# A change to a kernel

A Trainium2 kernel in raw Bass. Each change is traced through the code before it is run; then its result is given, and at the end why.

## The inputs

From the reference program:

~~~python
kernel_name = 'mk_conv_preact_d1_conv_nhwc512_r2_c3d0ce'
_drawn_inputs = setup_inputs
def setup_inputs(seed: int=0):
    np.random.seed(seed)
    _w = jnp.asarray
    def _rec_inputs():
        import jax
        import jax.numpy as jnp
        _gk = jax.random.key(seed)
        x = -0.0003957 + 1 * jax.random.normal(jax.random.fold_in(_gk, 1), (8, 56, 56, 256), jnp.float32)
        return x
    x = _rec_inputs()
    def _L0_conv_setup():
        import jax, jax.numpy as jnp
        import numpy as np
        DIM = 256
        HEADS = 8
        HEAD_DIM = DIM // HEADS
        N_WIN = 7
        TOPK = 4
        SCALE = DIM ** (-0.5)
        def _grid2seq(t, rs):
            B, C, H, W = t.shape
            rh, rw = (H // rs[0], W // rs[1])
            t = t.reshape(B, HEADS, HEAD_DIM, rh, rs[0], rw, rs[1])
            t = t.transpose(0, 1, 3, 5, 4, 6, 2)
            return (t.reshape(B, HEADS, rh * rw, rs[0] * rs[1], HEAD_DIM), rh, rw)
        def _seq2grid(t, rh, rw, rs):
            B, m, nreg, _, d = t.shape
            t = t.reshape(B, m, rh, rw, rs[0], rs[1], d)
            t = t.transpose(0, 1, 6, 2, 4, 3, 5)
            return t.reshape(B, m * d, rh * rs[0], rw * rs[1])
        key = jax.random.key(seed)
        ks = jax.random.split(key, 7)
        B, H, W = (8, 56, 56)
        x = jax.random.normal(ks[0], (B, H, W, DIM), dtype=jnp.float32)
        qkv_w = jax.random.normal(ks[1], (3 * DIM, DIM), dtype=jnp.float32) * DIM ** (-0.5)
        qkv_b = jnp.zeros((3 * DIM,), dtype=jnp.float32)
        lepe_w = jax.random.normal(ks[2], (DIM, 1, 3, 3), dtype=jnp.float32) * 0.1
        lepe_b = jnp.zeros((DIM,), dtype=jnp.float32)
        out_w = jax.random.normal(ks[3], (DIM, DIM), dtype=jnp.float32) * DIM ** (-0.5)
        out_b = jnp.zeros((DIM,), dtype=jnp.float32)
        return {'x': x, 'qkv_w': qkv_w, 'qkv_b': qkv_b, 'lepe_w': lepe_w, 'lepe_b': lepe_b, 'out_w': out_w, 'out_b': out_b}
    _L0_conv_all = _L0_conv_setup()
    _L0_conv_in = {k: v for k, v in _L0_conv_all.items() if k in ('qkv_w', 'qkv_b', 'lepe_w', 'lepe_b', 'out_w', 'out_b')}
    del _L0_conv_all
    return {'x': x, 'L0_conv_qkv_w': _L0_conv_in['qkv_w'], 'L0_conv_qkv_b': _L0_conv_in['qkv_b'], 'L0_conv_lepe_w': _L0_conv_in['lepe_w'], 'L0_conv_lepe_b': _L0_conv_in['lepe_b'], 'L0_conv_out_w': _L0_conv_in['out_w'], 'L0_conv_out_b': _L0_conv_in['out_b']}
def setup_inputs(seed=0):
    import zlib
    import numpy as np
    out = dict(_drawn_inputs(seed))
    spreads = {'L0_conv_qkv_b': (0.0, 0.1), 'L0_conv_lepe_b': (0.0, 0.1), 'L0_conv_out_b': (0.0, 0.1)}
    factors = {}
    for name, (base, spread) in spreads.items():
        noise = np.random.default_rng([zlib.crc32(name.encode()), seed]).standard_normal(out[name].shape)
        drawn = base * np.exp(spread * noise) if base else spread * noise
        out[name] = jnp.asarray(drawn.astype(out[name].dtype))
    for name, factor in factors.items():
        out[name] = (out[name] * factor).astype(out[name].dtype)
    return out
~~~

## The kernel

This version passes the check below. Parts that the changes do not touch are left out, as marked.

~~~python
from contextlib import ExitStack
import concourse.bass as bass
from concourse import mybir
F32 = mybir.dt.float32
U32 = mybir.dt.uint32
I32 = mybir.dt.int32
ALU = mybir.AluOpType
ACT = mybir.ActivationFunctionType
AX = mybir.AxisListType
P = 128
NB, H, W, C = 8, 56, 56, 256
HEADS, HD = 8, 32
NWIN, TOPK = 7, 4
RS = H // NWIN
RT = RS * RS
NREG = NWIN * NWIN
ROW = RS * W
TOK = H * W
KC = C // P
HG = P // HD
KEYS = TOPK * RT
CH = KEYS // P
TT = 2 * W
NT = ROW // TT
PADW = W + 2
GROUP = C // 32
EPS = 1e-5
SCALE = C ** -0.5
TAPS = 9
EARLY_TAPS = 3
LATE = KC * (TAPS - EARLY_TAPS)
X_TILES = KC * NWIN
X_AHEAD = 8
IN_A = 6
LAST = NWIN - 1
STEPS = (1, 1, 0, 1, 1, 1, 1)
STEPS_OF_LAST = (1, 1, 1, 0, 1, 1, 1)
IDX_BITS = 6
BY_DMA = (0, 1, 3)
BY_POOL = 2
SLOTS = 3
ALL = NB * NREG
ROWS = NB * NWIN
def attention_kernel(nc, x, w_qkv, w_out, b_qkv, b_out, w_tap, b_tap, ident_d, group_d, out):
# ... lines 45 to 47 left out
    with ExitStack() as ctx:
        def sb(name, shape, dt=F32):
            return ctx.enter_context(nc.sbuf_tensor(name, shape, dt))
        def sem(name):
            return ctx.enter_context(nc.semaphore(name))
        wqkv = sb("wqkv", [P, KC, 3 * C])
        wout = sb("wout", [P, KC, C])
# ... lines 55 to 59 left out
        ident = sb("ident", [P, P])
# ... lines 61 to 64 left out
        xn = sb("xn", [P, KC, TOK])
# ... lines 66 to 68 left out
        q_row = sb("q_row", [P, 2, KC, NWIN, RT])
        o_row = sb("o_row", [P, 2, KC, ROW])
        resid = sb("resid", [TT, 2, NT, C])
        probs = sb("probs", [P, 2, HG, KEYS])
        v_row = probs[:, 0, :, :].rearrange("p a b -> p (a b)")[:, 0:KC * ROW].rearrange("p (k t) -> p k t", k=KC)
        probs_t = sb("probs_t", [P, 2, 2 * CH * P])
        k_sel = sb("k_sel", [P, SLOTS, KC, KEYS])
        v_sel = sb("v_sel", [P, SLOTS, CH, C])
        tap_products = [probs_t[:, :, 0:ROW], o_row[:, 0, :, :]]
        neg_max = sb("neg_max", [P, 2, HG])
        denom = sb("denom", [P, 2, HG])
        rdenom = sb("rdenom", [P, 2, HG])
# ... lines 81 to 84 left out
        rstd = sb("rstd", [P, KC])
        neg_half = sb("neg_half", [P, KC])
        shift = sb("shift", [P, KC])
        x_sum = probs[:, 1, 1, 0:KC * NREG].rearrange("p (k r) -> p k r", k=KC)
        qk_mean = probs[:, 1, 0, 0:2 * KC * NREG].rearrange("p (m r) -> p m r", m=2 * KC)
        affinity = probs[0:NREG, 1, 2, 0:NREG]
        top = sb("top", [NREG, 8])
        top_idx = sb("top_idx", [NREG, 8], U32)
        packed_idx = sb("packed_idx", [NREG, TOPK], I32)
        idx_row = sb("idx_row", [1, NREG], I32)
        s_bank = ctx.enter_context(nc.psum_tensor("s_bank", [P, HG, 512], F32))
        bank = [s_bank[:, i, :] for i in range(HG)]
        bank += [ctx.enter_context(nc.psum_tensor(f"bank{i}", [P, 512], F32)) for i in range(HG, 8)]
# ... lines 98 to 115 left out
        taps_done, taps_added, lepe_begun, lepe_step = map(
            sem, ("taps_done", "taps_added", "lepe_begun", "lepe_step"))
        q_proj, q_evac_act, q_evac_dve = sem("q_proj"), sem("q_evac_act"), sem("q_evac_dve")
        scores_done, max_done, exp_done, inv_done, scaled_dve, scaled_pool = map(
            sem, ("scores_done", "max_done", "exp_done", "inv_done", "scaled_dve", "scaled_pool"))
        probs_turned, probs_t_evac, attn_done, o_row_done, out_proj, out_evac = map(
            sem, ("probs_turned", "probs_t_evac", "attn_done", "o_row_done", "out_proj", "out_evac"))
        def by_region(flat):
            return flat.rearrange("p (g r c) -> p r g c", g=NWIN, r=RS)
        def by_image(flat):
            return flat.rearrange("p (r g c) -> p r g c", r=RS, g=NWIN)
        def lepe_row(k, rr):
            return lepe[:, k, rr * ROW:(rr + 1) * ROW].rearrange("p (r c) -> p r c", c=W)
        def tap_input(t, k, rr):
            return v_pad[:, k, rr * RS + t // 3:rr * RS + t // 3 + RS, t % 3:t % 3 + W]
        N_WEIGHTS = 8
        def chosen(eng, r):
            word = eng.value_load(idx_row[0:1, r % NREG:r % NREG + 1])
            return [nc.s_assert_within((word >> (IDX_BITS * j)) & (2 ** IDX_BITS - 1), 0, NREG - 1,
                                       skip_runtime_bounds_check_because="max_index gives one of the 49 regions")
                    for j in range(TOPK)]
        block = ctx.enter_context(nc.Block())
        @block.sync
        def _(sp):
            sp.dma_start(x_in, x_img[0]).then_inc(x_in_done, 16)
            sp.dma_start(ident[:], ident_d).then_inc(weights_in, 16)
            sp.dma_start(group[:], group_d).then_inc(weights_in, 16)
            sp.dma_start(wqkv[:], w_qkv.rearrange("(k p) o -> p k o", p=P)).then_inc(weights_in, 16)
            sp.dma_start(bqkv[:], b_qkv).then_inc(weights_in, 16)
            sp.dma_start(taps[:], w_tap).then_inc(weights_in, 16)
# ... lines 146 to 148 left out
            def store_row(g):
                sp.wait_ge(out_evac, 2 * g + 2)
                sp.dma_start(out_rows[g], resid[:, g % 2, :, :]).then_inc(out_stored[g % 2], 16)
            def load_resid(g):
                if g >= 2:
                    sp.wait_ge(out_stored[g % 2], 16 * (g // 2))
                sp.dma_start(resid[:, g % 2, :, :], x_rows[g]).then_inc(resid_in[g % 2], 16)
            def select_values(r):
                reg = chosen(sp, r)
                if r >= SLOTS:
                    sp.wait_ge(attn_done, r - SLOTS + 1)
                for j in BY_DMA:
                    half = RT * (j % 2)
                    sp.dma_start(v_sel[half:half + RT, r % SLOTS, j // 2, :],
                                 v_tok[:, bass.ds(reg[j], 1), :]).then_inc(v_sel_in[r % SLOTS], 16)
# ... lines 164 to 188 left out
        def _(pool):
            pool.memset(neg_half[:], -0.5).then_inc(zeros_done, 1)
            def add_bias(g):
                pool.wait_ge(resid_in[g % 2], 16 * (g // 2 + 1))
                pool.tensor_tensor(resid[:, g % 2, :, :], resid[:, g % 2, :, :],
                                   bout[:, :].unsqueeze(1).to_broadcast([TT, NT, C]),
                                   ALU.add).then_inc(resid_ready, 1)
            def gather_keys(r, reg):
                if r >= SLOTS:
                    pool.wait_ge(scores_done, 2 * (r - SLOTS + 1))
                for j in range(TOPK):
                    last = pool.tensor_copy(k_sel[:, r % SLOTS, :, RT * j:RT * (j + 1)],
                                            k_all[:, :, bass.ds(reg[j] * RT, RT)])
                last.then_inc(k_sel_done, 1)
            def gather_values(r, reg):
                if r >= SLOTS:
                    pool.wait_ge(attn_done, r - SLOTS + 1)
                pool.tensor_copy(v_sel[0:RT, r % SLOTS, 1, :],
                                 v_tok[:, bass.ds(reg[BY_POOL], 1), :].rearrange("p n c -> p (n c)")
                                 ).then_inc(v_sel_done, 1)
            def scale_probs(r, u):
                pool.wait_ge(inv_done, 2 * r + u // 2 + 1)
                pool.tensor_scalar(probs[:, r % 2, u, :], probs[:, r % 2, u, :], rdenom[:, r % 2, u:u + 1], None,
                                   ALU.mult).then_inc(scaled_pool, 1)
            def multiply_taps(g, rr):
                pool.wait_ge(pad_evac, g + (1 if rr == LAST else 2))
                if g:
                    pool.wait_ge(lepe_begun, g)
                for t, k in ((2, 0), (2, 1), (1, 1)):
                    last = pool.tensor_tensor(tap_products[t - 1][:, k, :].rearrange("p (r c) -> p r c", c=W),
                                              tap_input(t, k, rr),
                                              taps[:, k, t:t + 1].unsqueeze(2).to_broadcast([P, RS, W]), ALU.mult)
                last.then_inc(taps_added, 1)
            def add_taps(g, rr):
                row = lepe[:, :, rr * ROW:(rr + 1) * ROW]
                pool.wait_ge(taps_done, g + 1)
                pool.wait_ge(taps_added, 2 * g + 1)
                pool.tensor_tensor(row, row, tap_products[0], ALU.add).then_inc(taps_added, 1)
                pool.wait_ge(taps_added, 2 * (g + 1))
                pool.tensor_tensor(row, row, tap_products[1], ALU.add).then_inc(lepe_begun, 1)
            pool.wait_ge(weights_in, 16 * N_WEIGHTS)
            pool.wait_ge(zeros_done, 1)
            for b in range(NB):
# ... lines 232 to 251 left out
                gather_values(first, reg[first])
                for r in range(first, first + NREG):
                    end = first + NREG
                    scale_probs(r, 1)
                    if r + 1 < end:
                        gather_values(r + 1, reg[r + 1])
                    scale_probs(r, 3)
                    if r + SLOTS < end:
                        reg[r + SLOTS] = chosen(pool, r + SLOTS)
                        gather_keys(r + SLOTS, reg[r + SLOTS])
# ... lines 262 to 264 left out
        def _(act):
            act.wait_ge(weights_in, 16 * N_WEIGHTS)
            act.wait_ge(setup_done, 1)
            def normalize(rr):
                for k in range(KC):
                    act.activation(xn[:, k, rr * ROW:(rr + 1) * ROW], xn[:, k, rr * ROW:(rr + 1) * ROW], ACT.Identity,
                                   bias=shift[:, k:k + 1], scale=rstd[:, k:k + 1]).then_inc(row_normed, 1)
            def multiply_taps(g, rr):
                act.wait_ge(pad_evac, g + (1 if rr == LAST else 2))
                if g:
                    act.wait_ge(lepe_begun, g)
                for k in range(KC):
                    act.activation(lepe_row(k, rr), tap_input(0, k, rr), ACT.Identity,
                                   bias=btap[:, k:k + 1], scale=taps[:, k, 0:1])
                act.activation(tap_products[0][:, 0, :].rearrange("p (r c) -> p r c", c=W),
                               tap_input(1, 0, rr), ACT.Copy, scale=taps[:, 0, 1:2]).then_inc(taps_done, 1)
            def qkv_row(b, rr):
# ... lines 282 to 284 left out
                for k in range(KC):
                    act.wait_ge(v_proj, KC * g + k + 1)
                    act.activation(by_region(v_row[:, k, :]), by_image(bank[2 + k][:, 0:ROW]), ACT.Identity,
                                   bias=bqkv[:, 2 * KC + k:2 * KC + k + 1]).then_inc(v_evac, 1)
                    ins = act.activation(v_pad[:, k, rr * RS + 1:rr * RS + 1 + RS, 1:1 + W],
                                         bank[2 + k][:, 0:ROW].rearrange("p (r c) -> p r c", c=W), ACT.Identity,
                                         bias=bqkv[:, 2 * KC + k:2 * KC + k + 1])
                ins.then_inc(pad_evac, 1)
                if rr < LAST:
                    normalize(rr + 1)
                for k in range(KC):
                    act.wait_ge(k_proj, KC * g + k + 1)
                    act.activation(by_region(k_all[:, k, rr * ROW:(rr + 1) * ROW]), by_image(bank[k][:, 0:ROW]),
                                   ACT.Identity, bias=bqkv[:, KC + k:KC + k + 1]).then_inc(k_evac, 1)
                if rr:
                    multiply_taps(g - 1, rr - 1)
                for m in (2, 3):
                    act.wait_ge(v_turned, 4 * g + m + 1)
                    n = min(2, NWIN - 2 * m)
                    act.copy(v_tok[:, rr * NWIN + 2 * m:rr * NWIN + 2 * m + n, :],
                             bank[4 + m][0:RT, 0:n * C].rearrange("p (n c) -> p n c", n=n)).then_inc(v_tok_evac, 1)
            def q_evac(g):
                act.wait_ge(q_proj, KC * g + 1)
                act.activation(q_row[:, g % 2, 0, :, :].rearrange("p g (r c) -> p r g c", r=RS),
                               by_image(bank[7][:, 0:ROW]), ACT.Identity,
                               bias=bq_scaled[:, 0:1], scale=SCALE).then_inc(q_evac_act, 1)
            def exp(r, u):
                act.wait_ge(max_done, 2 * r + u // 2 + 1)
                if r >= 2 and u == 0:
                    act.wait_ge(probs_turned, 2 * (r - 1))
                act.activation(probs[:, r % 2, u, :], bank[u][:, 0:KEYS], ACT.Exp, bias=neg_max[:, r % 2, u:u + 1],
                               accum_out=denom[:, r % 2, u:u + 1]).then_inc(exp_done, 1)
            def probs_t_out(r, hf):
                act.wait_ge(probs_turned, 2 * r + hf + 1)
                if r and hf == 0:
                    act.wait_ge(attn_done, r)
                act.copy(probs_t[:, hf, :], bank[4 + hf][:, :]).then_inc(probs_t_evac, 1)
            def x_out(b):
                for n in range(X_TILES):
                    t, k = divmod(n, KC)
                    act.wait_ge(x_turned, X_TILES * b + n + 1)
                    act.copy(xn[:, k, ROW * t:ROW * (t + 1)], bank[n % 4][:, 0:ROW]).then_inc(x_evac, 1)
            x_out(0)
            for b in range(NB):
                act.wait_ge(scale_ready, b + 1)
                act.wait_ge(pad_clear, 2 * (b + 1))
                normalize(0)
                for rr in range(NWIN):
                    qkv_row(b, rr)
                act.wait_ge(means_proj, b + 1)
                for m in range(2 * KC):
                    act.activation(qk_mean[:, m, :], bank[0][:, NREG * m:NREG * (m + 1)], ACT.Identity,
                                   bias=bqkv[:, m:m + 1], scale=1.0 / RT).then_inc(means_evac, 1)
                multiply_taps(b * NWIN + LAST, LAST)
                q_evac(b * NWIN)
                first, end = b * NREG, (b + 1) * NREG
                for u in range(HG):
                    exp(first, u)
                for r in range(first, end):
                    if r + 1 < end:
                        exp(r + 1, 0)
                        exp(r + 1, 1)
                    probs_t_out(r, 0)
                    if r + 1 < end:
                        exp(r + 1, 2)
                        exp(r + 1, 3)
                    if r % NWIN == 4 and r // NWIN % NWIN < LAST:
                        q_evac(r // NWIN + 1)
                    probs_t_out(r, 1)
                if b + 1 < NB:
                    x_out(b + 1)
        @block.vector
        def _(dve):
            own = [0]
            def settle(ins):
                own[0] += 1
                ins.then_inc(dve_self, 1)
                dve.wait_ge(dve_self, own[0])
            dve.wait_ge(weights_in, 16 * N_WEIGHTS)
            dve.tensor_scalar(bq_scaled[:], bqkv[:, 0:KC], SCALE, None, ALU.mult).then_inc(setup_done, 1)
            lepe_count = [0]
            lepe_at = {}
            def late_taps(b, rr, start, stop):
                for i in range(start, stop):
                    t, k = EARLY_TAPS + i // KC, i % KC
                    if i == 0:
                        dve.wait_ge(lepe_begun, b * NWIN + rr + 1)
                    if i >= KC:
                        dve.wait_ge(lepe_step, lepe_at[b, rr, k])
                    ins = dve.scalar_tensor_tensor(lepe_row(k, rr), tap_input(t, k, rr), taps[:, k, t:t + 1],
                                                   lepe_row(k, rr), ALU.mult, ALU.add)
                    if i == LATE - 1:
                        ins.then_inc(lepe_done, 1)
                    else:
                        lepe_count[0] += 1
                        lepe_at[b, rr, k] = lepe_count[0]
                        ins.then_inc(lepe_step, 1)
            def v_tok_out(b, rr):
                for m in range(2):
                    dve.wait_ge(v_turned, 4 * (b * NWIN + rr) + m + 1)
                    dve.tensor_copy(v_tok[:, rr * NWIN + 2 * m:rr * NWIN + 2 * m + 2, :],
                                    bank[4 + m][0:RT, :].rearrange("p (n c) -> p n c", n=2)).then_inc(v_tok_evac_dve, 1)
            def sums_row(b, rr):
                dve.wait_ge(row_normed, KC * (b * NWIN + rr + 1))
                for k in range(KC):
                    ins = dve.tensor_reduce(
                        x_sum[:, k, rr * NWIN:(rr + 1) * NWIN],
                        xn[:, k, rr * ROW:(rr + 1) * ROW].rearrange("p (r g c) -> p g r c", r=RS, g=NWIN), AX.XY, ALU.add)
                ins.then_inc(region_sums, 1)
            def q_evac(g):
                dve.wait_ge(q_proj, KC * g + 2)
                dve.tensor_scalar(q_row[:, g % 2, 1, :, :].rearrange("p g (r c) -> p r g c", r=RS),
                                  by_image(bank[7][:, 0:ROW]), SCALE,
                                  bq_scaled[:, 1:2], ALU.mult, ALU.add).then_inc(q_evac_dve, 1)
            def out_half(g, m):
                if m == 0:
                    dve.wait_ge(resid_ready, g + 1)
                dve.wait_ge(out_proj, 2 * g + m + 1)
                dve.tensor_tensor(resid[:, g % 2, 2 * m:2 * m + 2, :],
                                  bank[7][0:TT, :].rearrange("p (j c) -> p j c", j=2),
                                  resid[:, g % 2, 2 * m:2 * m + 2, :], ALU.add).then_inc(out_evac, 1)
            def maximum(r, hf):
                dve.wait_ge(scores_done, 2 * r + hf + 1)
                dve.tensor_reduce(neg_max[:, r % 2, 2 * hf:2 * hf + 2], s_bank[:, 2 * hf:2 * hf + 2, 0:KEYS],
                                  AX.X, ALU.max, negate=True).then_inc(max_done, 1)
            def invert(r, hf):
                dve.wait_ge(exp_done, HG * r + 2 * hf + 2)
                dve.reciprocal(rdenom[:, r % 2, 2 * hf:2 * hf + 2],
                               denom[:, r % 2, 2 * hf:2 * hf + 2]).then_inc(inv_done, 1)
            def scale_probs(r, u):
                dve.wait_ge(inv_done, 2 * r + u // 2 + 1)
                dve.tensor_scalar(probs[:, r % 2, u, :], probs[:, r % 2, u, :], rdenom[:, r % 2, u:u + 1], None,
                                  ALU.mult).then_inc(scaled_dve, 1)
            def take_region(r):
                g, rc = divmod(r, NWIN)
                rr = g % NWIN
                dve.wait_ge(attn_done, r + 1)
                cols = slice(RS * rc, RS * (rc + 1))
                dve.tensor_tensor(o_row[:, g % 2, :, :].rearrange("p k (r c) -> p k r c", c=W)[:, :, :, cols],
                                  bank[6][:, 0:KC * RT].rearrange("p (k r c) -> p k r c", k=KC, r=RS),
                                  lepe[:, :, rr * ROW:(rr + 1) * ROW].rearrange("p k (r c) -> p k r c", c=W)[:, :, :, cols],
                                  ALU.add).then_inc(o_row_done, 1)
            def x_stats(b, tiles):
                for n in tiles:
                    t, k = divmod(n, KC)
                    dve.wait_ge(x_evac, X_TILES * b + n + 1)
                    ins = dve.bn_stats(stats[:, k, t, :], xn[:, k, ROW * t:ROW * (t + 1)])
                    if n == X_TILES - 1:
                        ins.then_inc(stats_done, 1)
            def beside(b, rr, rc):
                if rr < LAST - 1:
                    late_taps(b, rr + 1, IN_A + sum(STEPS[:rc]), IN_A + sum(STEPS[:rc + 1]))
                if rr == 1:
                    late_taps(b, LAST, sum(STEPS_OF_LAST[:rc]), sum(STEPS_OF_LAST[:rc + 1]))
                if rr == LAST - 1:
                    late_taps(b, LAST, IN_A + sum(STEPS[:rc]), IN_A + sum(STEPS[:rc + 1]))
            def image(b):
                dve.wait_ge(stats_done, b + 1)
                for k in range(KC):
                    last = dve.bn_aggr(mv[:, k, :], stats[:, k, :, :])
                last.then_inc(mean_done, 1)
                dve.wait_ge(mean_taken, b + 1)
                settle(dve.tensor_tensor(dev[:], mv[:, :, 0], bank[4][:, 0:KC], ALU.subtract))
# ... lines 448 to 470 left out
                for j in range(TOPK - 2, -1, -1):
# ... lines 472 to 476 left out
                    else:
                        ins.then_inc(top_done, 1)
                late_taps(b, LAST - 1, 0, IN_A)
                q_evac(b * NWIN)
# ... lines 481 to 483 left out
                for r in range(first, end):
                    g, rc = divmod(r, NWIN)
                    rr = g % NWIN
                    invert(r, 0)
                    scale_probs(r, 0)
                    if r + 1 < end:
                        maximum(r + 1, 0)
                    invert(r, 1)
                    scale_probs(r, 2)
                    if r + 1 < end:
                        maximum(r + 1, 1)
                    if r > first:
                        take_region(r - 1)
                    if rr and rc in (2, 3):
                        out_half(g - 1, rc - 2)
                    if rr < LAST and rc == 5:
                        q_evac(g + 1)
                    beside(b, rr, rc)
                if b + 1 < NB:
                    x_stats(b + 1, range(X_AHEAD))
                take_region(end - 1)
                if b + 1 < NB:
                    x_stats(b + 1, range(X_AHEAD, X_TILES))
                for m in range(2):
# ... lines 508 to 512 left out
        def _(pe):
            pe.wait_ge(weights_in, 16 * N_WEIGHTS)
            def project(dst, col, rr, done):
                for k in range(KC):
                    last = pe.matmul(dst[:, 0:ROW], wqkv[:, k, col:col + P], xn[:, k, rr * ROW:(rr + 1) * ROW],
                                     start=(k == 0), stop=(k == KC - 1))
                last.then_inc(done, 1)
            def project_q(g, rr, k):
                if k:
                    pe.wait_ge(q_evac_act, g + 1)
                elif g:
                    pe.wait_ge(q_evac_dve, g)
                    if rr > 1:
                        pe.wait_ge(out_evac, 2 * (g - 1))
                    else:
                        pe.wait_ge(out_evac, 2 * (g - rr))
                project(bank[7], P * k, rr, q_proj)
            def out_half(g, m):
                if m == 0:
                    pe.wait_ge(o_row_done, NWIN * (g + 1))
                    pe.wait_ge(q_evac_dve, min(g + 2, (g // NWIN + 1) * NWIN) if g % NWIN == LAST else g + 1)
                else:
                    pe.wait_ge(out_evac, 2 * g + m)
                for j in (2 * m, 2 * m + 1):
                    for k in range(KC):
                        last = pe.matmul(bank[7][0:TT, C * (j % 2):C * (j % 2 + 1)],
                                         o_row[:, g % 2, k, TT * j:TT * (j + 1)], wout[:, k, :],
                                         start=(k == 0), stop=(k == KC - 1))
                last.then_inc(out_proj, 1)
            def scores(r, hf):
                g, rc = divmod(r, NWIN)
                if hf == 0:
                    pe.wait_ge(k_sel_done, r + 1)
                    if rc == 0:
                        pe.wait_ge(q_evac_act, g + 1)
                        pe.wait_ge(q_evac_dve, g + 1)
                if r:
                    pe.wait_ge(exp_done, HG * (r - 1) + 2 * hf + 2)
                for u in (2 * hf, 2 * hf + 1):
                    s = slice(HD * u, HD * (u + 1))
                    for k in range(KC):
                        last = pe.matmul(bank[u][RT * k:RT * (k + 1), 0:KEYS], q_row[s, g % 2, k, rc, :],
                                         k_sel[s, r % SLOTS, k, :], start=True, stop=True)
                last.then_inc(scores_done, 1)
            def turn_probs(r, hf):
                if r:
                    pe.wait_ge(probs_t_evac, 2 * (r - 1) + hf + 1)
                for u in (2 * hf, 2 * hf + 1):
                    if u % 2:
                        pe.wait_ge(scaled_pool, 2 * r + u // 2 + 1)
                    else:
                        pe.wait_ge(scaled_dve, 2 * r + u // 2 + 1)
                    for c in range(CH):
                        at = P * (CH * (u % 2) + c)
                        t = pe.transpose(bank[4 + hf][:, at:at + P], probs[:, r % 2, u, P * c:P * (c + 1)], ident[:])
                t.then_inc(probs_turned, 1)
            def attend(r):
                pe.wait_ge(v_sel_in[r % SLOTS], 16 * len(BY_DMA) * (r // SLOTS + 1))
                pe.wait_ge(v_sel_done, r + 1)
                if r:
                    pe.wait_ge(o_row_done, r)
                pe.wait_ge(probs_t_evac, 2 * r + 2)
                for k in range(KC):
                    for c in range(CH):
                        for u in range(HG):
                            head = HG * k + u
                            at = P * (CH * (u % 2) + c) + RT * k
                            last = pe.matmul(bank[6][HD * u:HD * (u + 1), RT * k:RT * (k + 1)],
                                             v_sel[:, r % SLOTS, c, HD * head:HD * (head + 1)],
                                             probs_t[:, u // 2, at:at + RT],
                                             start=(c == 0), stop=(c == CH - 1))
                last.then_inc(attn_done, 1)
            def turn_x(b, tiles):
                for n in tiles:
                    t, k = divmod(n, KC)
                    if n == 0:
                        pe.wait_ge(x_in_done, 16 * (b + 1))
                    if n >= 4:
                        pe.wait_ge(x_evac, X_TILES * b + n - 3)
                    elif b and n == 0:
                        pe.wait_ge(exp_done, HG * b * NREG)
                    for j in range(NT):
                        last = pe.transpose(bank[n % 4][:, TT * j:TT * (j + 1)],
                                            x_in[:, NT * t + j, P * k:P * (k + 1)], ident[0:TT, 0:TT])
                    last.then_inc(x_turned, 1)
            def image(b):
                pe.wait_ge(mean_done, b + 1)
                if b:
                    pe.wait_ge(probs_t_evac, 2 * b * NREG)
                pe.matmul(bank[4][:, 0:KC], group[:], mv[:, :, 0], start=True, stop=True).then_inc(mean_taken, 1)
                pe.wait_ge(var_done, b + 1)
# ... lines 604 to 606 left out
                for rr in range(NWIN):
# ... lines 608 to 621 left out
                    if b and rr == 0:
                        pe.wait_ge(out_evac, 2 * g)
                    for reg in range(NWIN):
                        for k in range(KC):
# ... lines 626 to 628 left out
                        if reg % 2 or reg == LAST:
                            last.then_inc(v_turned, 1)
                pe.wait_ge(region_sums, NWIN * (b + 1))
                pe.wait_ge(k_evac, X_TILES * (b + 1))
                for m in range(2 * KC):
                    for k in range(KC):
                        last = pe.matmul(bank[0][:, NREG * m:NREG * (m + 1)], wqkv[:, k, P * m:P * (m + 1)],
                                         x_sum[:, k, :], start=(k == 0), stop=(k == KC - 1))
                last.then_inc(means_proj, 1)
                pe.wait_ge(v_tok_evac, 2 * NWIN * (b + 1))
                pe.wait_ge(v_tok_evac_dve, 2 * NWIN * (b + 1))
                project_q(b * NWIN, 0, 0)
                pe.wait_ge(means_evac, 2 * KC * (b + 1))
                for k in range(KC):
                    last = pe.matmul(bank[6][0:NREG, 0:NREG], qk_mean[:, k, :], qk_mean[:, KC + k, :],
                                     start=(k == 0), stop=(k == KC - 1))
                last.then_inc(affinity_done, 1)
                project_q(b * NWIN, 0, 1)
                first, end = b * NREG, (b + 1) * NREG
                pe.wait_ge(top_done, b + 1)
                scores(first, 0)
                scores(first, 1)
                for r in range(first, end):
                    g, rc = divmod(r, NWIN)
                    rr = g % NWIN
                    if r + 1 < end:
                        scores(r + 1, 0)
                    turn_probs(r, 0)
                    if rr and rc in (2, 3):
                        out_half(g - 1, rc - 2)
                    if rr < LAST and rc in (4, 5):
                        project_q(g + 1, rr + 1, rc - 4)
                    if r + 1 < end:
                        scores(r + 1, 1)
                    if r > first:
                        attend(r - 1)
                    turn_probs(r, 1)
                if b + 1 < NB:
                    turn_x(b + 1, range(X_AHEAD))
                attend(end - 1)
                if b + 1 < NB:
                    turn_x(b + 1, range(X_AHEAD, X_TILES))
                for m in range(2):
                    out_half(b * NWIN + LAST, m)
            turn_x(0, range(X_TILES))
            for b in range(NB):
                image(b)
def kernel(x, L0_conv_qkv_w, L0_conv_qkv_b, L0_conv_lepe_w, L0_conv_lepe_b, L0_conv_out_w, L0_conv_out_b):
# ... lines 677 to 679 left out
    def chunked(a):
        a = np.asarray(a)
        return np.ascontiguousarray(np.moveaxis(a.reshape(-1, P, *a.shape[1:]), 0, 1))
# ... lines 683 to 694 left out
    args = [nc.dram_tensor(f"{n}_dram", list(a.shape), F32, kind="ExternalInput").ap() for n, a in arrays.items()]
    out = nc.dram_tensor("out_dram", [NB * NWIN, ROW, C], F32, kind="ExternalOutput").ap()
# ... lines 697 to 700 left out
~~~

## The check

Each version is built for the chip and then run in the instruction-level simulator with its race detector on. The run must end, and the outputs must be finite and agree with the reference within bounds. A version can fail by a data race, a semaphore race, a deadlock, NaN or inf, wrong values, a read of memory that it has not written, or a refusal by the build. The simulator fills memory that was never written with NaN and refuses most reads of bytes that still belong to an earlier tile. The race detector takes semaphore waits and drains, with what follows from them, as order. Queue order serves between TensorE's matmuls and transposes, except in the row-tile case below; on another engine it does not order a compute instruction's write after an earlier compute instruction's read, whatever the distance. It also counts as data races, when nothing orders them, two engines on one PSUM bank and 32-partition quadrant, reads included; two matmuls from different row tiles of one tiling mode into one bank and quadrant; and two Pool instructions in which different Q7 cores both read or both write the same 16 partitions, the cores being counted from each operand's start partition. A wait on an engine's compute instruction covers its earlier compute instructions. Most reads of SBUF or PSUM bytes last written under another tensor's name are refused, padding included.

## Change 1, to the kernel above

~~~diff
--- before.py
+++ after.py
@@ -69,8 +69,9 @@
         q_row = sb("q_row", [P, 2, KC, NWIN, RT])
         o_row = sb("o_row", [P, 2, KC, ROW])
         resid = sb("resid", [TT, 2, NT, C])
-        probs = sb("probs", [P, 2, HG, KEYS])
-        v_row = probs[:, 0, :, :].rearrange("p a b -> p (a b)")[:, 0:KC * ROW].rearrange("p (k t) -> p k t", k=KC)
+        probs = sb("probs", [P, HG, KEYS])
+        v_row = probs[:, :, :].rearrange("p a b -> p (a b)")[:, 0:KC * ROW].rearrange("p (k t) -> p k t", k=KC)
+        o_tok = sb("o_tok", [P, 2, HG, HD])
         probs_t = sb("probs_t", [P, 2, 2 * CH * P])
         k_sel = sb("k_sel", [P, SLOTS, KC, KEYS])
         v_sel = sb("v_sel", [P, SLOTS, CH, C])
@@ -85,9 +86,9 @@
         rstd = sb("rstd", [P, KC])
         neg_half = sb("neg_half", [P, KC])
         shift = sb("shift", [P, KC])
-        x_sum = probs[:, 1, 1, 0:KC * NREG].rearrange("p (k r) -> p k r", k=KC)
-        qk_mean = probs[:, 1, 0, 0:2 * KC * NREG].rearrange("p (m r) -> p m r", m=2 * KC)
-        affinity = probs[0:NREG, 1, 2, 0:NREG]
+        x_sum = sb("x_sum", [P, KC, NREG])
+        qk_mean = sb("qk_mean", [P, 2 * KC, NREG])
+        affinity = sb("affinity", [NREG, NREG])[:, :]
         top = sb("top", [NREG, 8])
         top_idx = sb("top_idx", [NREG, 8], U32)
         packed_idx = sb("packed_idx", [NREG, TOPK], I32)
@@ -116,8 +117,8 @@
         taps_done, taps_added, lepe_begun, lepe_step = map(
             sem, ("taps_done", "taps_added", "lepe_begun", "lepe_step"))
         q_proj, q_evac_act, q_evac_dve = sem("q_proj"), sem("q_evac_act"), sem("q_evac_dve")
-        scores_done, max_done, exp_done, inv_done, scaled_dve, scaled_pool = map(
-            sem, ("scores_done", "max_done", "exp_done", "inv_done", "scaled_dve", "scaled_pool"))
+        scores_done, max_done, exp_done, inv_done, o_normed, o_turned = map(
+            sem, ("scores_done", "max_done", "exp_done", "inv_done", "o_normed", "o_turned"))
         probs_turned, probs_t_evac, attn_done, o_row_done, out_proj, out_evac = map(
             sem, ("probs_turned", "probs_t_evac", "attn_done", "o_row_done", "out_proj", "out_evac"))
         def by_region(flat):
@@ -206,10 +207,6 @@
                 pool.tensor_copy(v_sel[0:RT, r % SLOTS, 1, :],
                                  v_tok[:, bass.ds(reg[BY_POOL], 1), :].rearrange("p n c -> p (n c)")
                                  ).then_inc(v_sel_done, 1)
-            def scale_probs(r, u):
-                pool.wait_ge(inv_done, 2 * r + u // 2 + 1)
-                pool.tensor_scalar(probs[:, r % 2, u, :], probs[:, r % 2, u, :], rdenom[:, r % 2, u:u + 1], None,
-                                   ALU.mult).then_inc(scaled_pool, 1)
             def multiply_taps(g, rr):
                 pool.wait_ge(pad_evac, g + (1 if rr == LAST else 2))
                 if g:
@@ -252,10 +249,8 @@
                 gather_values(first, reg[first])
                 for r in range(first, first + NREG):
                     end = first + NREG
-                    scale_probs(r, 1)
                     if r + 1 < end:
                         gather_values(r + 1, reg[r + 1])
-                    scale_probs(r, 3)
                     if r + SLOTS < end:
                         reg[r + SLOTS] = chosen(pool, r + SLOTS)
                         gather_keys(r + SLOTS, reg[r + SLOTS])
@@ -310,12 +305,16 @@
                                bias=bq_scaled[:, 0:1], scale=SCALE).then_inc(q_evac_act, 1)
             def exp(r, u):
                 act.wait_ge(max_done, 2 * r + u // 2 + 1)
-                if r >= 2 and u == 0:
-                    act.wait_ge(probs_turned, 2 * (r - 1))
-                act.activation(probs[:, r % 2, u, :], bank[u][:, 0:KEYS], ACT.Exp, bias=neg_max[:, r % 2, u:u + 1],
+                if r:
+                    act.wait_ge(probs_turned, 2 * (r - 1) + u // 2 + 1)
+                if r >= 2:
+                    act.wait_ge(inv_done, r - 1)
+                act.activation(probs[:, u, :], bank[u][:, 0:KEYS], ACT.Exp, bias=neg_max[:, r % 2, u:u + 1],
                                accum_out=denom[:, r % 2, u:u + 1]).then_inc(exp_done, 1)
             def probs_t_out(r, hf):
                 act.wait_ge(probs_turned, 2 * r + hf + 1)
+                if r % NREG == 0 and hf == 0:
+                    act.wait_ge(lepe_begun, NWIN * (r // NREG + 1))
                 if r and hf == 0:
                     act.wait_ge(attn_done, r)
                 act.copy(probs_t[:, hf, :], bank[4 + hf][:, :]).then_inc(probs_t_evac, 1)
@@ -341,16 +340,17 @@
                 for u in range(HG):
                     exp(first, u)
                 for r in range(first, end):
+                    g, rc = divmod(r, NWIN)
+                    probs_t_out(r, 0)
                     if r + 1 < end:
                         exp(r + 1, 0)
                         exp(r + 1, 1)
-                    probs_t_out(r, 0)
+                    probs_t_out(r, 1)
                     if r + 1 < end:
                         exp(r + 1, 2)
                         exp(r + 1, 3)
-                    if r % NWIN == 4 and r // NWIN % NWIN < LAST:
-                        q_evac(r // NWIN + 1)
-                    probs_t_out(r, 1)
+                    if rc == 1 and g % NWIN < LAST:
+                        q_evac(g + 1)
                 if b + 1 < NB:
                     x_out(b + 1)
         @block.vector
@@ -407,21 +407,24 @@
                 dve.wait_ge(scores_done, 2 * r + hf + 1)
                 dve.tensor_reduce(neg_max[:, r % 2, 2 * hf:2 * hf + 2], s_bank[:, 2 * hf:2 * hf + 2, 0:KEYS],
                                   AX.X, ALU.max, negate=True).then_inc(max_done, 1)
-            def invert(r, hf):
-                dve.wait_ge(exp_done, HG * r + 2 * hf + 2)
-                dve.reciprocal(rdenom[:, r % 2, 2 * hf:2 * hf + 2],
-                               denom[:, r % 2, 2 * hf:2 * hf + 2]).then_inc(inv_done, 1)
-            def scale_probs(r, u):
-                dve.wait_ge(inv_done, 2 * r + u // 2 + 1)
-                dve.tensor_scalar(probs[:, r % 2, u, :], probs[:, r % 2, u, :], rdenom[:, r % 2, u:u + 1], None,
-                                  ALU.mult).then_inc(scaled_dve, 1)
+            def invert(r):
+                dve.wait_ge(exp_done, HG * (r + 1))
+                dve.reciprocal(rdenom[:, r % 2, :], denom[:, r % 2, :]).then_inc(inv_done, 1)
+            def normalize_o(r):
+                dve.wait_ge(attn_done, r + 1)
+                dve.wait_ge(inv_done, r + 1)
+                dve.tensor_tensor(o_tok[:, r % 2, :, :], bank[6][:, 0:P].rearrange("p (u d) -> p u d", u=HG),
+                                  rdenom[:, r % 2, :].unsqueeze(2).to_broadcast([P, HG, HD]),
+                                  ALU.mult).then_inc(o_normed, 1)
             def take_region(r):
                 g, rc = divmod(r, NWIN)
                 rr = g % NWIN
-                dve.wait_ge(attn_done, r + 1)
+                dve.wait_ge(o_turned, r + 1)
+                if r % NREG == 0:
+                    dve.wait_ge(lepe_begun, NWIN * (r // NREG + 1))
                 cols = slice(RS * rc, RS * (rc + 1))
                 dve.tensor_tensor(o_row[:, g % 2, :, :].rearrange("p k (r c) -> p k r c", c=W)[:, :, :, cols],
-                                  bank[6][:, 0:KC * RT].rearrange("p (k r c) -> p k r c", k=KC, r=RS),
+                                  bank[6][:, P:2 * P].rearrange("p (k r c) -> p k r c", k=KC, r=RS),
                                   lepe[:, :, rr * ROW:(rr + 1) * ROW].rearrange("p k (r c) -> p k r c", c=W)[:, :, :, cols],
                                   ALU.add).then_inc(o_row_done, 1)
             def x_stats(b, tiles):
@@ -484,23 +487,23 @@
                 for r in range(first, end):
                     g, rc = divmod(r, NWIN)
                     rr = g % NWIN
-                    invert(r, 0)
-                    scale_probs(r, 0)
                     if r + 1 < end:
                         maximum(r + 1, 0)
-                    invert(r, 1)
-                    scale_probs(r, 2)
+                    if r > first:
+                        normalize_o(r - 1)
                     if r + 1 < end:
                         maximum(r + 1, 1)
+                    invert(r)
                     if r > first:
                         take_region(r - 1)
-                    if rr and rc in (2, 3):
-                        out_half(g - 1, rc - 2)
+                    if rr and rc in (2, 4):
+                        out_half(g - 1, rc // 2 - 1)
                     if rr < LAST and rc == 5:
                         q_evac(g + 1)
                     beside(b, rr, rc)
                 if b + 1 < NB:
                     x_stats(b + 1, range(X_AHEAD))
+                normalize_o(end - 1)
                 take_region(end - 1)
                 if b + 1 < NB:
                     x_stats(b + 1, range(X_AHEAD, X_TILES))
@@ -517,28 +520,38 @@
                     last = pe.matmul(dst[:, 0:ROW], wqkv[:, k, col:col + P], xn[:, k, rr * ROW:(rr + 1) * ROW],
                                      start=(k == 0), stop=(k == KC - 1))
                 last.then_inc(done, 1)
-            def project_q(g, rr, k):
-                if k:
-                    pe.wait_ge(q_evac_act, g + 1)
-                elif g:
-                    pe.wait_ge(q_evac_dve, g)
-                    if rr > 1:
-                        pe.wait_ge(out_evac, 2 * (g - 1))
+            def project_q(g, k, part):
+                rr = g % NWIN
+                if part == 0:
+                    if k:
+                        pe.wait_ge(q_evac_act, g + 1)
+                        if rr > 1:
+                            pe.wait_ge(out_evac, 2 * (g - 1))
+                    elif g:
+                        pe.wait_ge(q_evac_dve, g)
+                        if rr == 0:
+                            pe.wait_ge(out_evac, 2 * g)
+                ins = pe.matmul(bank[7][:, 0:ROW], wqkv[:, part, P * k:P * (k + 1)],
+                                xn[:, part, rr * ROW:(rr + 1) * ROW], start=(part == 0), stop=(part == KC - 1))
+                if part == KC - 1:
+                    ins.then_inc(q_proj, 1)
+            def project_out(g, j):
+                if j == 0:
+                    pe.wait_ge(o_row_done, NWIN * (g + 1))
+                    if g % NWIN < LAST - 1:
+                        pe.wait_ge(q_evac_act, g + 3)
+                    elif g % NWIN == LAST - 1:
+                        pe.wait_ge(q_evac_dve, g + 2)
                     else:
-                        pe.wait_ge(out_evac, 2 * (g - rr))
-                project(bank[7], P * k, rr, q_proj)
-            def out_half(g, m):
-                if m == 0:
-                    pe.wait_ge(o_row_done, NWIN * (g + 1))
-                    pe.wait_ge(q_evac_dve, min(g + 2, (g // NWIN + 1) * NWIN) if g % NWIN == LAST else g + 1)
-                else:
-                    pe.wait_ge(out_evac, 2 * g + m)
-                for j in (2 * m, 2 * m + 1):
-                    for k in range(KC):
-                        last = pe.matmul(bank[7][0:TT, C * (j % 2):C * (j % 2 + 1)],
-                                         o_row[:, g % 2, k, TT * j:TT * (j + 1)], wout[:, k, :],
-                                         start=(k == 0), stop=(k == KC - 1))
-                last.then_inc(out_proj, 1)
+                        pe.wait_ge(out_evac, 2 * g)
+                elif j == 2:
+                    pe.wait_ge(out_evac, 2 * g + 1)
+                for k in range(KC):
+                    ins = pe.matmul(bank[7][0:TT, C * (j % 2):C * (j % 2 + 1)],
+                                    o_row[:, g % 2, k, TT * j:TT * (j + 1)], wout[:, k, :],
+                                    start=(k == 0), stop=(k == KC - 1))
+                if j % 2:
+                    ins.then_inc(out_proj, 1)
             def scores(r, hf):
                 g, rc = divmod(r, NWIN)
                 if hf == 0:
@@ -558,13 +571,10 @@
                 if r:
                     pe.wait_ge(probs_t_evac, 2 * (r - 1) + hf + 1)
                 for u in (2 * hf, 2 * hf + 1):
-                    if u % 2:
-                        pe.wait_ge(scaled_pool, 2 * r + u // 2 + 1)
-                    else:
-                        pe.wait_ge(scaled_dve, 2 * r + u // 2 + 1)
+                    pe.wait_ge(exp_done, HG * r + u + 1)
                     for c in range(CH):
                         at = P * (CH * (u % 2) + c)
-                        t = pe.transpose(bank[4 + hf][:, at:at + P], probs[:, r % 2, u, P * c:P * (c + 1)], ident[:])
+                        t = pe.transpose(bank[4 + hf][:, at:at + P], probs[:, u, P * c:P * (c + 1)], ident[:])
                 t.then_inc(probs_turned, 1)
             def attend(r):
                 pe.wait_ge(v_sel_in[r % SLOTS], 16 * len(BY_DMA) * (r // SLOTS + 1))
@@ -572,16 +582,20 @@
                 if r:
                     pe.wait_ge(o_row_done, r)
                 pe.wait_ge(probs_t_evac, 2 * r + 2)
-                for k in range(KC):
+                for u in range(HG):
                     for c in range(CH):
-                        for u in range(HG):
+                        for k in range(KC):
                             head = HG * k + u
                             at = P * (CH * (u % 2) + c) + RT * k
-                            last = pe.matmul(bank[6][HD * u:HD * (u + 1), RT * k:RT * (k + 1)],
+                            last = pe.matmul(bank[6][RT * k:RT * (k + 1), HD * u:HD * (u + 1)],
+                                             probs_t[:, u // 2, at:at + RT],
                                              v_sel[:, r % SLOTS, c, HD * head:HD * (head + 1)],
-                                             probs_t[:, u // 2, at:at + RT],
                                              start=(c == 0), stop=(c == CH - 1))
                 last.then_inc(attn_done, 1)
+            def turn_o(r):
+                pe.wait_ge(o_normed, r + 1)
+                pe.transpose(bank[6][:, P:2 * P], o_tok[:, r % 2, :, :].rearrange("p u d -> p (u d)"),
+                             ident[:]).then_inc(o_turned, 1)
             def turn_x(b, tiles):
                 for n in tiles:
                     t, k = divmod(n, KC)
@@ -637,13 +651,15 @@
                 last.then_inc(means_proj, 1)
                 pe.wait_ge(v_tok_evac, 2 * NWIN * (b + 1))
                 pe.wait_ge(v_tok_evac_dve, 2 * NWIN * (b + 1))
-                project_q(b * NWIN, 0, 0)
+                for part in range(KC):
+                    project_q(b * NWIN, 0, part)
                 pe.wait_ge(means_evac, 2 * KC * (b + 1))
                 for k in range(KC):
                     last = pe.matmul(bank[6][0:NREG, 0:NREG], qk_mean[:, k, :], qk_mean[:, KC + k, :],
                                      start=(k == 0), stop=(k == KC - 1))
                 last.then_inc(affinity_done, 1)
-                project_q(b * NWIN, 0, 1)
+                for part in range(KC):
+                    project_q(b * NWIN, 1, part)
                 first, end = b * NREG, (b + 1) * NREG
                 pe.wait_ge(top_done, b + 1)
                 scores(first, 0)
@@ -654,22 +670,37 @@
                     if r + 1 < end:
                         scores(r + 1, 0)
                     turn_probs(r, 0)
-                    if rr and rc in (2, 3):
-                        out_half(g - 1, rc - 2)
-                    if rr < LAST and rc in (4, 5):
-                        project_q(g + 1, rr + 1, rc - 4)
+                    if r > first:
+                        attend(r - 1)
+                    if rr < LAST and rc == 0:
+                        project_q(g + 1, 0, 0)
+                    if rr and rc == 2:
+                        project_out(g - 1, 1)
+                    if rr and rc == 3:
+                        project_out(g - 1, 2)
+                    if rr < LAST and rc == 5:
+                        project_q(g + 1, 1, 1)
                     if r + 1 < end:
                         scores(r + 1, 1)
+                    turn_probs(r, 1)
                     if r > first:
-                        attend(r - 1)
-                    turn_probs(r, 1)
+                        turn_o(r - 1)
+                    if rr < LAST and rc == 0:
+                        project_q(g + 1, 0, 1)
+                    if rr and rc == 1:
+                        project_out(g - 1, 0)
+                    if rr and rc == 3:
+                        project_out(g - 1, 3)
+                    if rr < LAST and rc == 4:
+                        project_q(g + 1, 1, 0)
                 if b + 1 < NB:
                     turn_x(b + 1, range(X_AHEAD))
                 attend(end - 1)
+                turn_o(end - 1)
                 if b + 1 < NB:
                     turn_x(b + 1, range(X_AHEAD, X_TILES))
-                for m in range(2):
-                    out_half(b * NWIN + LAST, m)
+                for j in range(NT):
+                    project_out(b * NWIN + LAST, j)
             turn_x(0, range(X_TILES))
             for b in range(NB):
                 image(b)
~~~

### Trace

1. Hunks in order.
 - `probs` loses its two-slot axis: [P, 4, 256]. `v_row` aliases it. New `o_tok` [P, 2, 4, 32].
 - `x_sum`, `qk_mean`, `affinity` become own tensors.
 - Semaphores `scaled_dve`, `scaled_pool` go; `o_normed`, `o_turned` come.
 - Pool: `scale_probs` and its two calls go.
 - ACT: `exp` waits on `probs_turned` and `inv_done`; `probs_t_out` waits on `lepe_begun`; loop reordered; `q_evac` moves to rc 1.
 - DVE: one `invert(r)` per region, new `normalize_o` on bank 6; `take_region` reads bank 6 columns 128:256 after `o_turned`; second `out_half` moves to rc 4.
 - PE: `project_q` split by part, `project_out` by j (bank 7); `turn_probs` waits `exp_done`; `attend` swaps operands; new `turn_o`; loop reordered.

2. Space and names. `probs` gives back 4096 bytes per partition; `o_tok` takes 1024, the three others 392 + 784 + 196. The total falls. `v_row` needs 2*448 = 896 of 1024 elements. `x_sum` is written by `sums_row`, `qk_mean` by the ACT means loop, each before PE reads it. The lines that fill `affinity` are left out.

3. Arithmetic. Scores put head 4k+u in bank u, partitions 64k+q, so `denom[:, r % 2, u]` is indexed by (k,q). The transposed block has keys on partitions and (k q) on columns. New matmul: stationary `probs_t[:, u // 2, at:at + RT]` [128, 64], moving v [128, 32], output partitions 64k..64k+63, columns 32u. `normalize_o` multiplies by `rdenom` per (k,q) and u: right. `turn_o` gives partition 32u+d, column 64k+q, and `take_region` reads "p (k r c)". Normalising after the sum is the same value.

4. Do the accumulation groups clear one another in bank 6? For u=0 the order is c0k0, c0k1, c1k0, c1k1. k=0 covers quadrants 0-1 and k=1 quadrants 2-3, which the Trainium skill's PSUM page treats as independent. Each group in a quadrant ends before u+1 starts there. K is 128 throughout, so no differing row tiles. All 128x128 values are written before the read.

5. Bank 6 handovers. `normalize_o(r)` waits `attn_done` r+1; `turn_o(r)` waits `o_normed` r+1; `take_region(r)` waits `o_turned` r+1; `attend(r+1)` waits `o_row_done` r+1. The chain alternates PE and DVE strictly. Each DVE instruction has one PSUM input, and both engines may access PSUM.

6. Single `probs`. `exp(r,u)` overwrites what `turn_probs(r-1,u//2)` read: `probs_turned, 2 * (r - 1) + u // 2 + 1` is exactly that. For r=1, u=2 the value is 2. The next image's `v_row` is written by ACT after `probs_t_out(end-1,1)`, which waited 2*end. `exp(first)` over `v_row` follows `max_done`, hence `scores_done`, hence the earlier PE transposes.

7. Two-slot statistics. `exp(r)` overwrites `denom` of r-2; `inv_done` r-1 covers inverts 0..r-2. `neg_max` of r+2 follows `scores_done`, whose matmuls waited for `exp_done` of r+1. Is `rdenom` overwritten by `invert(r)` while `normalize_o(r-2)` reads it, with DVE queue order not enough? Between them `take_region(r-2)` waits `o_turned` r-1, which needed `o_normed` r-1; ordered. `o_tok` slot r%2 is freed by the same wait, since `turn_o(r-2)` had finished.

8. Removed waits. Pool's `scale_probs` tied `probs_t` to the taps product that aliases it. Now `probs_t_out(first,0)` waits `lepe_begun` 7(b+1), incremented by the final `add_taps`, and `take_region(first)` waits it too, covering `o_row[:, 0]`. The calls of `add_taps` are left out. DVE's wait on its own `inv_done` also completed `late_taps` before `take_region` read `lepe`. For row rr+1 the last late tap is issued at rc 6; `take_region(7(rr+1))` waits `o_turned`, which follows `normalize_o` of that region, issued later on DVE than the tap. That wait covers it.

9. Could the next image's taps overwrite `o_row[:, 0]` or `probs_t` early? They wait `pad_evac`, from ACT after a `v_proj` issued behind the last `project_out` and `attend`; that holds.

10. Bank 7, middle row g (rr=3). rc 0: `project_q(g+1,0,·)` waits `q_evac_dve` g+1; DVE's `out_half(g-2,1)` at rc 4 precedes `q_evac(g)` at rc 5, so both reads are over. rc 1: ACT evacuates k=0; `project_out(g-1,0)` waits `q_evac_act, g + 3` with its g one lower, hence q row g+1. rc 2: j=1 raises `out_proj` to 2(g-1)+1; DVE's first half follows. rc 3: j=2 waits `out_evac` 2(g-1)+1, then j=3. rc 4: DVE's second half; `project_q(g+1,1,0)` waits `out_evac` 2g. rc 5: part 1, then DVE `q_evac`. No other bank-7 matmul falls between the parts of a group. For rr=LAST the j=0 wait is `q_evac_dve` g+1, already reached; for the final row it is `out_evac` 2g. Row zero skips `project_out`, and its `project_q(7b+1,1,0)` waits `q_evac_act` 7b+2.

11. Deadlock at r = 7g+1? PE: scores(r+1,0), turn(r,0), attend(r-1), scores(r+1,1), turn(r,1), turn_o(r-1), project_out(g-1,0), the last needing ACT's `q_evac(g+1)` at the end of ACT's r. ACT first needs `attn_done` r, `max_done` for r+1 and `inv_done` r, where `invert(r-1)` belongs to DVE's previous trip. DVE's second maximum follows `normalize_o(r-1)`, which needs `attend(r-1)` and `invert(r-1)` of the previous trip. That attend needs `probs_t_evac` 2r and `o_row_done` r-1, both of trip r-1. `invert(r)` needs `exp(r,·)`, issued by ACT in trip r-1. Everything required precedes the PE block.

12. First trip: `exp(0,·)` waits only `max_done`; the first maxima sit in left-out lines. Last trip: `turn_x` for 8 tiles needs `x_evac`, reachable since ACT left its loop after `turn(end-1,1)`. `attend(end-1)` then `turn_o` need `normalize_o(end-1)`, behind DVE `x_stats` on those 8 tiles. No cycle.

13. Pool at trip r: `gather_values(r+1)` waits `attn_done` r-1; `gather_keys(r+3)` waits `scores_done` 2(r+1), needed by PE only at trip r+2. SP's loop is left out; `out_evac` 2g now arrives one region later (rc 4 rather than 3), which a `store_row` wait ahead of `select_values` would feel. The printed lines do not show that order.

14. `q_row` slot: ACT writes row g+1 at rc 1 of g; its `q_proj` follows on PE the scores of row g-1, the last readers of that slot. No reader remains.

15. Weighing: no race, cycle, illegal operand or value error is found. The riskiest new access is `invert(r)` over `rdenom` still used by `normalize_o(r-2)`, closed by `dve.wait_ge(o_turned, r + 1)` in `take_region`. Residual risk lies in the unseen SP order and bank-7 timing. The forecast is that it passes.

Verdict before the run: it passes the check (chance of passing: 84 in 100).

### Result

The version passed the check. It also gave the right result on a Trainium2 chip.

## Why change 1 passed

A near version failed with a data race:

~~~text
RaceCondition: Single-core race (core 0)
WRITE(probs_t) without proper synchronization with prior op READ(probs_t) which is Pool instruction #55, but this WRITE is only synchronized with Pool instructions through #50.
Prior Instruction I-13896 :  PL TensorTensor wait:S[taps_added]>=13 out=[dt.float32@lepe_set+2688:[[6272, 128], [3136, 2], [1, 448]]] in=[dt.float32@lepe_set+2688:[[6272, 128], [3136, 2], [1, 448]], dt.float32@probs_t_set:[[1024, 128], [512, 2], [1, 448]]] op=AluOpType.add  update:S[taps_added]++1
[cut]
~~~

From that version to this one:

~~~diff
--- before.py
+++ after.py
@@ -314,4 +314,6 @@
             def probs_t_out(r, hf):
                 act.wait_ge(probs_turned, 2 * r + hf + 1)
+                if r % NREG == 0 and hf == 0:
+                    act.wait_ge(lepe_begun, NWIN * (r // NREG + 1))
                 if r and hf == 0:
                     act.wait_ge(attn_done, r)
@@ -419,4 +421,6 @@
                 rr = g % NWIN
                 dve.wait_ge(o_turned, r + 1)
+                if r % NREG == 0:
+                    dve.wait_ge(lepe_begun, NWIN * (r // NREG + 1))
                 cols = slice(RS * rc, RS * (rc + 1))
                 dve.tensor_tensor(o_row[:, g % 2, :, :].rearrange("p k (r c) -> p k r c", c=W)[:, :, :, cols],
~~~

The easiest place to break was `probs_t`, whose bytes also serve as `tap_products[0]`. Pool's `add_taps` for the last row of an image reads them, while ACT's first `probs_t_out` of that image overwrites them. In the earlier passing kernel the link was indirect. Pool issued `scale_probs(first, 1)`, likely behind `add_taps` (those calls are left out). PE's `turn_probs` waited `scaled_pool`, and ACT waited `probs_turned`. Change 1 removes that Pool step, so `probs_turned` now follows `exp_done`, which reaches Pool only through earlier steps such as `k_sel_done` and not through this `add_taps`.

The near version shows the gap. Its message names the Pool read I-13896, waiting `S[taps_added]>=13`. Since `2 * g + 1` is 13 at g = 6, this is the first add of image 0's last row. Among the printed writers of `probs_t`, the later calls of both `multiply_taps` wait on `lepe_begun`, which leaves ACT's copy in `probs_t_out` as the unnamed write, ordered with Pool only through #50, before #55.

The added `act.wait_ge(lepe_begun, NWIN * (r // NREG + 1))` waits for 7 at r = 0. `lepe_begun` rises on row 6's second add, and a wait on an engine's compute instruction covers its earlier compute instructions, so the first add's read is covered too. The second added wait, in `take_region`, guards `o_row[:, 0]`, which is `tap_products[1]`; the message does not report that buffer. The deciding rule is the check's own: waits make order. The message confirms it. The version also gave the right result on the chip.

The trace in hindsight. Step 8 decided it: it lists the wait that left with Pool's `scale_probs`, names the `probs_t` alias, and closes it with `lepe_begun` 7(b+1). The near version's race is that very gap, although step 15 names `rdenom` as the riskiest access. One phrase in step 12 is wrong: `attend(end-1)` does not need `normalize_o(end-1)`, which itself waits on that attend; only `turn_o` needs it, so the finding of no cycle stands. Steps 8, 9, 12 and 13 rested partly on left-out lines: the `add_taps` calls, parts of `image`, the first maxima and the SP loop. The run settles step 13's open doubt for this version: the SP order causes no deadlock.

To carry over. When a change removes an engine's step from a chain, list which aliased buffers that step's semaphore also protected, and check that each next writer is still ordered after the old reader: by a wait on it or on a later compute instruction of its engine, directly or through other waits, or by a drain with what follows from it.
